# A change to a kernel

A Trainium2 kernel in raw Bass for eight cores. Each change is traced through the code before it is run; then its result is given, and at the end why.

## The inputs

From the reference program:

~~~python
kernel_name = 'mk_seq_postln_d1_jaxref_2048_18c506'
~~~

The reference program's inputs, by name, type and shape, before any split over the cores:

~~~text
L0_attn_x: float32 [2, 4096, 2048]
L0_attn_wq: float32 [2048, 2048]
L0_attn_wk: float32 [2048, 2048]
L0_attn_wv: float32 [2048, 2048]
L0_attn_wo: float32 [2048, 2048]
L0_attn_fq1_w: float32 [128, 128]
L0_attn_fq1_b: float32 [128]
L0_attn_fq2_w: float32 [128, 128]
L0_attn_fq2_b: float32 [128]
L0_attn_fk1_w: float32 [128, 128]
L0_attn_fk1_b: float32 [128]
L0_attn_fk2_w: float32 [128, 128]
L0_attn_fk2_b: float32 [128]
L0_attn_norm_w: float32 [128]
L0_ffn_W_g: float32 [8192, 2048]
L0_ffn_W_u: float32 [8192, 2048]
L0_ffn_W_d: float32 [2048, 8192]
~~~

## The kernel

This version passes the check below. Parts that the changes do not touch are left out, as marked.

~~~python
import contextlib
import numpy as np
import concourse.bass as bass
import concourse.mybir as mybir
from concourse.bass_utils import run_bass_kernel_spmd
F32 = mybir.dt.float32
BF16 = mybir.dt.bfloat16
AF = mybir.ActivationFunctionType
ALU = mybir.AluOpType
AX = mybir.AxisListType
H, DK, D, T, R, NCORE = 16, 128, 2048, 1024, 8192, 8
SCALE = float(DK) ** -0.5
G = 4
NCH = 8
OWN = 6
NT = G * NCH
MAGIC = 1.5 * 2.0 ** 23
NR = R // 128
RING = 5
PRING = 10
def jk(n, h):
    g, c = divmod(n, NCH)
    return 40 * g + (4 * c if c <= OWN else 32) + h
def jq(n, h):
    return jk(n, h) + 4
def nsu(g, i):
    return 13 * g + i
def build_nc():
    nc = bass.Bass("TRN2", target_bir_lowering=False)
    def din(name, shape):
        return nc.dram_tensor(name, shape, F32, kind="ExternalInput").ap()
# ... lines 32 to 37 left out
    wg = din("wg", [NR, 128, 2048])
    wu = din("wu", [NR, 128, 2048])
    wd = din("wd", [8, 4, 128, 4096])
    fw = din("fw", [4, 128, 128])
    cols = din("cols", [128, 5])
    out = nc.dram_tensor("out", [8, 128, D], F32, kind="ExternalOutput").ap()
    root = contextlib.ExitStack()
    with root:
        base = -(-nc.sbuf_base // 64) * 64
        def at(name, kib, ncols, dtype):
            return nc.alloc_sbuf_tensor_at(name, [128, ncols], dtype, offset=base + int(kib * 1024))
        PS = [root.enter_context(nc.psum_tensor(f"ps{i}", [128, 512], F32)) for i in range(8)]
        def sem(name):
            return root.enter_context(nc.semaphore(name))
# ... lines 52 to 60 left out
        st = [at(f"st{i}", 2.75 + 0.25 * i, 24, F32) for i in range(2)]
        mv = [at(f"mv{i}", 3.25 + 0.0625 * i, 2, F32) for i in range(2)]
        sd = [at(f"sd{i}", 3.375 + 0.0625 * i, 1, F32) for i in range(2)]
        rs = [at(f"rs{i}", 3.5 + 0.0625 * i, 1, F32) for i in range(2)]
# ... lines 65 to 71 left out
        nm = [at(f"nm{i}", 4.5 + 0.0625 * i, 1, F32) for i in range(2)]
        ox = at("ox", 6, 8 * 2048, BF16)
        oxv = ox[:, :].rearrange("p (t j c) -> p t j c", j=16, c=128)
        wkb = [at(f"wkb{h}", 38 + 4 * h, 2048, BF16) for h in range(4)]
        wvb = [at(f"wvb{q}", 54 + 4 * q, 2048, BF16) for q in range(4)]
        wqb = [at(f"wqb{h}", 70 + 4 * h, 2048, BF16) for h in range(4)]
        xs = [[at(f"xs{s}_{q}", 86 + 16 * s + 4 * q, 2048, BF16) for q in range(4)] for s in range(3)]
        kfm = [at(f"kfm{s}", 134 + 12 * s, 2048, BF16) for s in range(3)]
        ktm = [at(f"ktm{s}", 138 + 12 * s, 2048, BF16) for s in range(3)]
        vtm = [at(f"vtm{s}", 142 + 12 * s, 2048, BF16) for s in range(3)]
        q2 = [at(f"q2{s}", 170 + 4 * s, 2048, BF16) for s in range(2)]
        kb = [at(f"kb{s}", 178 + s, 512, BF16) for s in range(3)]
        t1 = [at(f"t1{s}", 181 + 2 * s, 512, F32) for s in range(2)]
        ms = [at(f"ms{s}", 185 + s, 512, BF16) for s in range(2)]
        sq = at("sq", 187, 512, F32)
        sbf = [at(f"sbf{s}", 189 + s, 512, BF16) for s in range(2)]
        orm = [at(f"orm{s}", 191 + s, 512, BF16) for s in range(2)]
        iot = at("iot", 194, 512, F32)
# ... lines 90 to 93 left out
        wo_at = [118, 86, 38, 54]
        wob = [at(f"wob{j}", wo_at[j // 4] + 4 * (j % 4), 2048, BF16) for j in range(H)]
        acc_at = [70, 78, 102, 110, 158, 134, 142, 150]
        acc = [at(f"acc{t}", acc_at[t], D, F32) for t in range(8)]
        tq = at("tq", 194, D, F32)
        qb = [at("qb0", 202, D, BF16), at("qb1", 166, D, BF16)]
        gu_at = [170, 178, 38, 46, 54]
        gb = [at(f"gb{s}", gu_at[s], 2048, BF16) for s in range(RING)]
        ub = [at(f"ub{s}", gu_at[s] + 4, 2048, BF16) for s in range(RING)]
        pr_at = [86 + 2 * s for s in range(8)] + [62, 64]
        pb = [at(f"pb{s}", pr_at[s], 1024, BF16) for s in range(PRING)]
        sg = [at(f"sg{s}", 66 + 2 * s, 512, F32) for s in range(2)]
        wd_at = [118, 126, 186, 194]
        db = [at(f"db{s}", wd_at[s], 4096, BF16) for s in range(4)]
        dbv = [t[:, :].rearrange("p (r o) -> p r o", o=512) for t in db]
        c_po = sem("c_po")
# ... lines 110 to 134 left out
        v_or = sem("v_or")
# ... lines 136 to 139 left out
        p_wo = sem("p_wo")
        v_u = sem("v_u")
# ... lines 142 to 148 left out
        a_t = sem("a_t")
        v_cl = sem("v_cl")
        v_q = sem("v_q")
        d_xq = [sem(f"d_xq{t}") for t in range(8)]
        d_g = [sem(f"d_g{s}") for s in range(RING)]
        d_u = [sem(f"d_u{s}") for s in range(RING)]
        d_d = [sem(f"d_d{s}") for s in range(4)]
        a_gs = sem("a_gs")
        a_us = sem("a_us")
        a_ds = sem("a_ds")
        p_g = sem("p_g")
        p_u = sem("p_u")
        a_g = sem("a_g")
        v_p = sem("v_p")
        p_d = sem("p_d")
        v_a = sem("v_a")
        v_n = sem("v_n")
        a_n = sem("a_n")
        d_out = sem("d_out")
        def ups(lo, hi):
            for rt in range(lo, hi):
                if rt < 3:
                    if rt == 0:
                        for half in range(2):
                            for r in range(3):
                                yield 3 * half + r, r, half
                    continue
                for half in range(2):
                    yield 2 * rt + half, rt, half
        def up_done(rt):
            return 3 + rt + 1 if rt < 3 else 2 * rt + 2
        block = root.enter_context(nc.Block())
        @block.tensor
        def _(e):
            def xq_(n, q):
                return xs[n % 3][q][:, :].rearrange("p (d t) -> p d t", t=512)
            def headchain(n, h, w, dsem, bank):
                g = n // NCH
                e.wait_ge(dsem[h], 16 * (g + 1))
# ... lines 188 to 350 left out
            def wo_last(tt):
                e.wait_ge(d_ot[tt % 2], 16 * ((24 + tt) // 2 + 1))
                for os_ in range(4):
                    wo_part(tt, os_, 12, 16)
# ... lines 355 to 377 left out
            def up(k, rt, half):
                s = rt % RING
                if k == 0:
                    for t in range(4):
                        e.wait_ge(d_xq[t], 16)
                if k == 3:
                    for t in range(4, 8):
                        e.wait_ge(d_xq[t], 16)
                for ps, ring, sg_, dn, pd in ((k % 2, gb, a_gs, a_g, p_g), (2 + k % 2, ub, a_us, v_p, p_u)):
                    w_ = ring[s][:, :].rearrange("p (d r) -> p d r", r=128)
                    e.wait_ge(sg_, rt + 1)
                    if k < 2:
                        e.wait_ge(v_u, 28 + ps + 1)
                    if k >= 2:
                        e.wait_ge(dn, k - 1)
                    for dt in range(16):
                        m = e.matmul(PS[ps][:, :], w_[:, dt, :], oxv[:, 4 * half:4 * half + 4, dt, :],
                                     start=(dt == 0), stop=(dt == 15))
                    m.then_inc(pd, 1)
            def down(rg, os_, tt, i):
                if i >= 4:
                    e.wait_ge(v_a, i - 3)
                for r in range(8):
                    m = e.matmul(PS[4 + i % 4][:, :], pb[(8 * rg + r) % PRING][:, tt * 128:(tt + 1) * 128],
                                 dbv[os_][:, r, :], start=(r == 0), stop=(r == 7))
                m.then_inc(p_d, 1)
            def down_group(rg):
                e.wait_ge(v_p, up_done(8 * rg + 7))
                if rg == 0:
                    e.wait_ge(v_or, 32)
                for a in range(32):
                    os_, tt = (a // 8, a % 8) if rg < 7 else (a % 4, a // 4)
                    e.wait_ge(a_ds, 4 * rg + os_ + 1)
                    down(rg, os_, tt, 32 * rg + a)
            for rg in range(8):
                for k, rt, half in ups(8 * rg + (1 if rg > 0 else 0), 8 * rg + 8):
                    up(k, rt, half)
                if rg < 7:
                    for k, rt, half in ups(8 * rg + 8, 8 * rg + 9):
                        up(k, rt, half)
                down_group(rg)
        @block.vector
        def _(e):
            def evac(j, bank):
                e.wait_ge(p_kq, j + 1)
                if j >= 3:
                    e.wait_ge(p_f2, j - 2)
                e.tensor_copy(kb[j % 3][:, :], PS[bank][:, :]).then_inc(v_kb, 1)
            def product(j, b2, dst):
                e.wait_ge(p_f2, j + 1)
                e.wait_ge(a_t1, j + 1)
                e.scalar_tensor_tensor(dst, PS[3][:, :], bc[:, b2:b2 + 1], t1[j % 2][:, :],
                                       op0=ALU.add, op1=ALU.mult).then_inc(v_pr, 1)
            def kproduct(n, h):
                if h == 0 and n >= 3:
# ... lines 433 to 547 left out
            SM = 5
            def stats(tt):
                r = tt % 2
                e.wait_ge(v_st, 4 * tt + 4)
                if tt >= 2:
                    e.wait_ge(a_sd, tt - 1)
                e.bn_aggr(mv[r][:, :], st[r][:, :]).then_inc(v_mv, 1)
            def quant1(tt):
                r = tt % 2
                b = SM * tt
                e.wait_ge(a_sd, tt + 1)
                if tt >= 2:
                    e.wait_ge(a_y, tt - 1)
                e.reciprocal(rs[r][:, :], sd[r][:, :]).then_inc(v_sm, 1)
                e.wait_ge(v_sm, b + 1)
                e.scalar_tensor_tensor(nm[r][:, :], mv[r][:, 0:1], -1.0, rs[r][:, :],
                                       op0=ALU.mult, op1=ALU.mult).then_inc(v_y, 1)
                if tt >= 2:
                    e.wait_ge(a_s2, tt - 1)
                e.tensor_scalar(vy[r][:, :], mv[r][:, 1:2], rs[r][:, :], rs[r][:, :],
                                op0=ALU.mult, op1=ALU.mult).then_inc(v_sm, 1)
                e.wait_ge(a_y, tt + 1)
                e.reduce_max(am[r][:, :], acc[tt][:, :], axis=AX.X,
                             apply_absolute_value=True).then_inc(v_sm, 1)
                e.wait_ge(v_sm, b + 3)
                e.reciprocal(ra[r][:, :], am[r][:, :]).then_inc(v_sm, 1)
                e.wait_ge(v_sm, b + 4)
                if tt >= 2:
                    e.wait_ge(a_t, tt - 1)
                e.tensor_scalar(qs[r][:, :], ra[r][:, :], 127.0, None, op0=ALU.mult).then_inc(v_sm, 1)
            def quant2(tt):
                r = tt % 2
                e.wait_ge(a_s2, tt + 1)
                e.reciprocal(rs2[r][:, :], sd2[r][:, :]).then_inc(v_cl, 1)
                e.wait_ge(v_cl, 3 * tt + 1)
                e.tensor_scalar(ds_[r][:, :], am[r][:, :], rs2[r][:, :], 1.0 / 127.0,
                                op0=ALU.mult, op1=ALU.mult).then_inc(v_cl, 1)
                e.wait_ge(a_t, tt + 1)
                e.tensor_scalar(tq[:, :], tq[:, :], MAGIC - 128.0, MAGIC + 127.0,
                                op0=ALU.max, op1=ALU.min).then_inc(v_cl, 1)
                e.wait_ge(v_cl, 3 * tt + 3)
                if tt >= 2:
                    e.wait_ge(d_xq[tt - 2], 16)
                e.tensor_scalar(qb[r][:, :], tq[:, :], MAGIC, ds_[r][:, :],
                                op0=ALU.subtract, op1=ALU.mult).then_inc(v_q, 1)
            for j in range(8, 12):
                wscale(j)
# ... lines 595 to 613 left out
            for tt in range(1, 8):
# ... lines 615 to 623 left out
                quant1(tt)
            quant2(7)
            def mul(k, rt, half):
                s = rt % PRING
                e.wait_ge(p_u, k + 1)
                e.wait_ge(a_g, k + 1)
                if rt >= PRING and half == 0:
                    e.wait_ge(p_d, 32 * ((rt - PRING) // 8 + 1))
                e.tensor_tensor(pb[s][:, half * 512:(half + 1) * 512], PS[2 + k % 2][:, :],
                                sg[k % 2][:, :], op=ALU.mult).then_inc(v_p, 1)
            def add(rg, os_, tt, i):
                o_ = acc[tt][:, os_ * 512:(os_ + 1) * 512]
                e.wait_ge(p_d, i + 1)
                e.tensor_tensor(o_, PS[4 + i % 4][:, :], o_, op=ALU.add).then_inc(v_a, 1)
            e.wait_ge(p_wo, 32)
            for rg in range(8):
                for k, rt, half in ups(8 * rg + (1 if rg > 0 else 0), 8 * rg + 8):
                    mul(k, rt, half)
                if rg < 7:
                    for k, rt, half in ups(8 * rg + 8, 8 * rg + 9):
                        mul(k, rt, half)
                if rg == 0:
                    e.wait_ge(a_t, 8)
                else:
                    e.wait_ge(v_a, 32 * rg)
                for a in range(32):
                    os_, tt = (a // 8, a % 8) if rg < 7 else (a % 4, a // 4)
                    add(rg, os_, tt, 32 * rg + a)
                    if rg == 7:
                        e.wait_ge(v_a, 32 * rg + a + 1)
                        if tt >= 2 and os_ == 0:
                            e.wait_ge(v_n, 7 * (tt - 2) + 5)
                        e.bn_stats(st[tt % 2][:, os_ * 6:(os_ + 1) * 6],
                                   acc[tt][:, os_ * 512:(os_ + 1) * 512]).then_inc(v_n, 1)
                        if os_ == 3:
                            r = tt % 2
                            b = 7 * tt
                            e.wait_ge(v_n, b + 4)
                            if tt >= 2:
                                e.wait_ge(a_n, 2 * (tt - 2) + 1)
                            e.bn_aggr(mv[r][:, :], st[r][:, :]).then_inc(v_n, 1)
                            e.wait_ge(a_n, 2 * tt + 1)
                            e.reciprocal(rs[r][:, :], sd[r][:, :]).then_inc(v_n, 1)
                            e.wait_ge(v_n, b + 6)
                            e.scalar_tensor_tensor(nm[r][:, :], mv[r][:, 0:1], -1.0, rs[r][:, :],
                                                   op0=ALU.mult, op1=ALU.mult).then_inc(v_n, 1)
                            if tt == 7:
                                e.tensor_scalar(acc[7][:, 0:1024], acc[7][:, 0:1024], mv[r][:, 0:1],
                                                rs[r][:, :], op0=ALU.subtract, op1=ALU.mult).then_inc(v_n, 1)
        @block.scalar
        def _(e):
            def bias1(j, b1, scale):
                e.wait_ge(p_f1, j + 1)
                if j >= 2:
                    e.wait_ge(v_pr, j - 1)
                e.activation(t1[j % 2][:, :], PS[2][:, :], AF.Identity, bias=bc[:, b1:b1 + 1],
                             scale=scale).then_inc(a_t1, 1)
            def kbias(n, h):
                bias1(jk(n, h), 2, 1.0)
            def qbias(n, h):
                bias1(jq(n, h), 0, SCALE)
# ... lines 685 to 715 left out
            def o_tail(g, i):
                square(g, i)
                roots(g, i)
                if i < 7:
                    cast(g, i + 1)
# ... lines 721 to 760 left out
            def dev(tt):
                r = tt % 2
                e.wait_ge(v_mv, tt + 1)
                e.activation(sd[r][:, :], mv[r][:, 1:2], AF.Sqrt, bias=eps5[:, :]).then_inc(a_sd, 1)
            def yrow(tt):
                r = tt % 2
                e.wait_ge(v_y, tt + 1)
                e.activation(acc[tt][:, :], acc[tt][:, :], AF.Identity, bias=nm[r][:, :],
                             scale=rs[r][:, :]).then_inc(a_y, 1)
            def dev2(tt):
                r = tt % 2
                e.wait_ge(v_sm, 5 * tt + 2)
                if tt >= 2:
                    e.wait_ge(v_cl, 3 * (tt - 2) + 1)
                e.activation(sd2[r][:, :], vy[r][:, :], AF.Sqrt, bias=eps8[:, :]).then_inc(a_s2, 1)
                e.wait_ge(v_sm, 5 * tt + 5)
                if tt > 0:
                    e.wait_ge(v_q, tt)
                e.activation(tq[:, :], acc[tt][:, :], AF.Identity, bias=mag[:, :],
                             scale=qs[r][:, :]).then_inc(a_t, 1)
            def signs(rt):
                s = rt % RING
                e.wait_ge(d_g[s], 16 * (rt // RING + 1))
                e.sign(gb[s][:, :], gb[s][:, :]).then_inc(a_gs, 1)
                e.wait_ge(d_u[s], 16 * (rt // RING + 1))
                e.sign(ub[s][:, :], ub[s][:, :]).then_inc(a_us, 1)
            def dsigns(k):
                e.wait_ge(d_d[k % 4], 16 * (k // 4 + 1))
                e.sign(db[k % 4][:, :], db[k % 4][:, :]).then_inc(a_ds, 1)
# ... lines 790 to 793 left out
            for tt in range(1, 8):
# ... lines 795 to 797 left out
                if tt in (4, 5):
                    signs(tt - 4)
            def silu(k):
                e.wait_ge(p_g, k + 1)
                if k >= 2:
                    e.wait_ge(v_p, k - 1)
                e.activation(sg[k % 2][:, :], PS[k % 2][:, :], AF.Silu).then_inc(a_g, 1)
            signs(2)
            for k in range(2 * NR):
                silu(k)
                if k % 2 == 1:
                    rt = (k - 1) // 2 + 3
                    if rt < NR:
                        signs(rt)
                    if (k // 2) % 2 == 0:
                        dsigns(k // 4)
            for tt in range(8):
                r = tt % 2
                e.wait_ge(v_n, 7 * tt + 5)
                e.activation(sd[r][:, :], mv[r][:, 1:2], AF.Sqrt, bias=eps5[:, :]).then_inc(a_n, 1)
                e.wait_ge(v_n, 7 * tt + 7)
                lo = 0 if tt < 7 else 1024
                e.activation(acc[tt][:, lo:], acc[tt][:, lo:], AF.Identity, bias=nm[r][:, :],
                             scale=rs[r][:, :]).then_inc(a_n, 1)
        @block.gpsimd
        def _(e):
            def load(dst, src, sem_):
                e.dma_start(out=dst, in_=src).then_inc(sem_, 16)
            def xload(n):
# ... lines 827 to 872 left out
            def woload(j):
                load(wob[j][:, :], wo[j], d_wo[j])
# ... lines 875 to 895 left out
            for s in range(2):
                e.wait_ge(d_ot[s], 256)
            e.wait_ge(v_or, 32)
            def guload(rt):
                s = rt % RING
                if rt >= RING:
                    o = rt - RING
                    k = 3 + o if o < 3 else 2 * o + 1
                    e.wait_ge(p_u, k + 1)
                load(gb[s][:, :], wg[rt], d_g[s])
                load(ub[s][:, :], wu[rt], d_u[s])
            def dload(k):
                rg, os_ = divmod(k, 4)
                if rg > 0:
                    e.wait_ge(p_d, 32 * (rg - 1) + 8 * (os_ + 1))
                load(db[os_][:, :], wd[rg, os_], d_d[os_])
            guload(0)
            guload(1)
            e.wait_ge(p_wo, 32)
            guload(2)
            for t in range(4, 8):
                e.wait_ge(d_xq[t], 16)
            guload(3)
            guload(4)
            e.wait_ge(v_q, 8)
            for k in range(4):
                dload(k)
            for rt in range(5, NR):
                guload(rt)
                rg, r = divmod(rt, 8)
                if rg > 0 and r >= 4:
                    dload(4 * rg + r - 4)
        @block.sync
        def _(e):
            def ktr(n):
                e.wait_ge(v_pr, jk(n, 3) + 1)
                if n >= 3:
                    g, c = divmod(n - 3, NCH)
                    if c < OWN:
                        e.wait_ge(p_su, nsu(g, c) + 1)
                    else:
                        e.wait_ge(p_su, nsu(g, 10 if c == OWN else 13))
                e.dma_start_transpose(out=ktm[n % 3][:, :].rearrange("p (b d) -> p b d", d=128),
                                      in_=kfm[n % 3][:, :]).then_inc(d_kt[n % 3], 16)
            def otr(g, i):
                k = 8 * g + i
                e.wait_ge(v_or, k + 1)
                e.dma_start_transpose(out=oxv[:, i, 4 * g:4 * g + 4, :],
                                      in_=orm[k % 2][:, :]).then_inc(d_ot[k % 2], 16)
            for n in range(NT):
                g, c = divmod(n, NCH)
                if c == 1 and g > 0:
                    otr(g - 1, 7)
                if c == 0 and g > 0:
                    otr(g - 1, 4)
                ktr(n)
                if c == 0 and g > 0:
                    otr(g - 1, 5)
                    otr(g - 1, 6)
                if c == 7:
                    for i in range(4):
                        otr(g, i)
            for i in range(4, 8):
                otr(3, i)
            for tt in range(8):
                e.wait_ge(v_q, tt + 1)
                e.wait_ge(p_wo, 4 * tt + 4)
                e.dma_start_transpose(out=oxv[:, tt, :, :], in_=qb[tt % 2][:, :]).then_inc(d_xq[tt], 16)
            for tt in range(7):
                e.wait_ge(a_n, 2 * tt + 2)
                e.dma_start(out=out[tt], in_=acc[tt][:, :]).then_inc(d_out, 16)
            e.wait_ge(v_n, 57)
            e.dma_start(out=out[7][:, 0:1024], in_=acc[7][:, 0:1024]).then_inc(d_out, 16)
            e.wait_ge(a_n, 16)
            e.dma_start(out=out[7][:, 1024:2048], in_=acc[7][:, 1024:2048]).then_inc(d_out, 16)
            e.wait_ge(d_out, 144)
    return nc
_NC_CACHE = None
def kernel(L0_attn_x, L0_attn_wq, L0_attn_wk, L0_attn_wv, L0_attn_wo,
# ... lines 975 to 977 left out
    def a32(a):
        return np.asarray(a, dtype=np.float32)
    def lay(a):
        return np.ascontiguousarray(a)
    def heads(w):
        w = a32(w)
        n = w.shape[0] // 128
        return lay(w.reshape(n, 128, 16, 128).transpose(0, 3, 2, 1)).reshape(n, 128, 2048)
    def quarters(w):
        w = a32(w)
        n = w.shape[0] // 512
        return lay(w.reshape(n, 512, 4, 4, 128).transpose(0, 2, 4, 3, 1)).reshape(n, 4, 128, 2048)
    x = a32(L0_attn_x)
    wd = a32(L0_ffn_W_d)
    ws = {
# ... lines 993 to 995 left out
        "wd": lay(wd.reshape(4, 512, 8, 8, 128).transpose(2, 0, 4, 3, 1)).reshape(8, 4, 128, 4096),
# ... lines 997 to 1011 left out
    if _NC_CACHE is None:
        _NC_CACHE = build_nc()
# ... lines 1014 to 1020 left out
~~~

## The check

Each version is built for the chip and then run in the instruction-level simulator with its race detector on. The run must end, and the outputs must be finite and agree with the reference within bounds. A version can fail by a data race, a semaphore race, a deadlock, NaN or inf, wrong values, a read of memory that it has not written, or a refusal by the build. The simulator fills memory that was never written with NaN and refuses most reads of bytes that still belong to an earlier tile.

## Change 1, to the kernel above

~~~diff
--- before.py
+++ after.py
@@ -5,6 +5,7 @@
 from concourse.bass_utils import run_bass_kernel_spmd
 F32 = mybir.dt.float32
 BF16 = mybir.dt.bfloat16
+F16 = mybir.dt.float16
 AF = mybir.ActivationFunctionType
 ALU = mybir.AluOpType
 AX = mybir.AxisListType
@@ -16,8 +17,7 @@
 NT = G * NCH
 MAGIC = 1.5 * 2.0 ** 23
 NR = R // 128
-RING = 5
-PRING = 10
+NU = NR
 def jk(n, h):
     g, c = divmod(n, NCH)
     return 40 * g + (4 * c if c <= OWN else 32) + h
@@ -37,7 +37,7 @@
     wo = din("wo", [H, 128, D])
     wg = din("wg", [NR, 128, 2048])
     wu = din("wu", [NR, 128, 2048])
-    wd = din("wd", [8, 4, 128, 4096])
+    wd = din("wd", [16, 4, 128, 2048])
     fw = din("fw", [4, 128, 128])
     cols = din("cols", [128, 5])
     out = nc.dram_tensor("out", [8, 128, D], F32, kind="ExternalOutput").ap()
@@ -70,42 +70,53 @@
         qs = [at(f"qs{i}", 4.25 + 0.0625 * i, 1, F32) for i in range(2)]
         ds_ = [at(f"ds{i}", 4.375 + 0.0625 * i, 1, F32) for i in range(2)]
         nm = [at(f"nm{i}", 4.5 + 0.0625 * i, 1, F32) for i in range(2)]
-        ox = at("ox", 6, 8 * 2048, BF16)
+        ox = at("ox", 5, 8 * 2048, BF16)
         oxv = ox[:, :].rearrange("p (t j c) -> p t j c", j=16, c=128)
-        wkb = [at(f"wkb{h}", 38 + 4 * h, 2048, BF16) for h in range(4)]
-        wvb = [at(f"wvb{q}", 54 + 4 * q, 2048, BF16) for q in range(4)]
-        wqb = [at(f"wqb{h}", 70 + 4 * h, 2048, BF16) for h in range(4)]
-        xs = [[at(f"xs{s}_{q}", 86 + 16 * s + 4 * q, 2048, BF16) for q in range(4)] for s in range(3)]
-        kfm = [at(f"kfm{s}", 134 + 12 * s, 2048, BF16) for s in range(3)]
-        ktm = [at(f"ktm{s}", 138 + 12 * s, 2048, BF16) for s in range(3)]
-        vtm = [at(f"vtm{s}", 142 + 12 * s, 2048, BF16) for s in range(3)]
-        q2 = [at(f"q2{s}", 170 + 4 * s, 2048, BF16) for s in range(2)]
-        kb = [at(f"kb{s}", 178 + s, 512, BF16) for s in range(3)]
-        t1 = [at(f"t1{s}", 181 + 2 * s, 512, F32) for s in range(2)]
-        ms = [at(f"ms{s}", 185 + s, 512, BF16) for s in range(2)]
-        sq = at("sq", 187, 512, F32)
-        sbf = [at(f"sbf{s}", 189 + s, 512, BF16) for s in range(2)]
-        orm = [at(f"orm{s}", 191 + s, 512, BF16) for s in range(2)]
-        iot = at("iot", 194, 512, F32)
+        xq = at("xq", 5, 8 * 2048, F16)
+        xqv = xq[:, :].rearrange("p (t j c) -> p t j c", j=16, c=128)
+        wkb = [at(f"wkb{h}", 37 + 4 * h, 2048, BF16) for h in range(4)]
+        wvb = [at(f"wvb{q}", 53 + 4 * q, 2048, BF16) for q in range(4)]
+        wqb = [at(f"wqb{h}", 69 + 4 * h, 2048, BF16) for h in range(4)]
+        xs = [[at(f"xs{s}_{q}", 85 + 16 * s + 4 * q, 2048, BF16) for q in range(4)] for s in range(3)]
+        kfm = [at(f"kfm{s}", 133 + 12 * s, 2048, BF16) for s in range(3)]
+        ktm = [at(f"ktm{s}", 137 + 12 * s, 2048, BF16) for s in range(3)]
+        vtm = [at(f"vtm{s}", 141 + 12 * s, 2048, BF16) for s in range(3)]
+        q2 = [at(f"q2{s}", 169 + 4 * s, 2048, BF16) for s in range(2)]
+        kb = [at(f"kb{s}", 177 + s, 512, BF16) for s in range(3)]
+        t1 = [at(f"t1{s}", 180 + 2 * s, 512, F32) for s in range(2)]
+        ms = [at(f"ms{s}", 184 + s, 512, BF16) for s in range(2)]
+        sq = at("sq", 186, 512, F32)
+        sbf = [at(f"sbf{s}", 188 + s, 512, BF16) for s in range(2)]
+        orm = [at(f"orm{s}", 190 + s, 512, BF16) for s in range(2)]
+        iot = at("iot", 193, 512, F32)
         kfv = [t[:, :].rearrange("p (h t c) -> p h t c", h=4, c=128) for t in kfm]
         ktv = [t[:, :].rearrange("p (h t d) -> p h t d", h=4, d=128) for t in ktm]
         vtv = [t[:, :].rearrange("p (t e) -> p t e", e=512) for t in vtm]
         q2v = [t[:, :].rearrange("p (h t c) -> p h t c", h=4, c=128) for t in q2]
-        wo_at = [118, 86, 38, 54]
+        wo_at = [117, 85, 37, 53]
         wob = [at(f"wob{j}", wo_at[j // 4] + 4 * (j % 4), 2048, BF16) for j in range(H)]
-        acc_at = [70, 78, 102, 110, 158, 134, 142, 150]
+        acc_at = [69, 77, 101, 109, 157, 133, 141, 149]
         acc = [at(f"acc{t}", acc_at[t], D, F32) for t in range(8)]
-        tq = at("tq", 194, D, F32)
-        qb = [at("qb0", 202, D, BF16), at("qb1", 166, D, BF16)]
-        gu_at = [170, 178, 38, 46, 54]
-        gb = [at(f"gb{s}", gu_at[s], 2048, BF16) for s in range(RING)]
-        ub = [at(f"ub{s}", gu_at[s] + 4, 2048, BF16) for s in range(RING)]
-        pr_at = [86 + 2 * s for s in range(8)] + [62, 64]
-        pb = [at(f"pb{s}", pr_at[s], 1024, BF16) for s in range(PRING)]
-        sg = [at(f"sg{s}", 66 + 2 * s, 512, F32) for s in range(2)]
-        wd_at = [118, 126, 186, 194]
-        db = [at(f"db{s}", wd_at[s], 4096, BF16) for s in range(4)]
+        tq = at("tq", 193, D, F32)
+        qb = [at("qb0", 201, D, F16), at("qb1", 165, D, F16)]
+        raw_at = [169, 177, 185]
+        rwb = [[at(f"rwb{s}_{a}", raw_at[s] + 4 * a, 2048, BF16) for a in range(2)] for s in range(3)]
+        rwh = [[at(f"rwh{s}_{a}", raw_at[s] + 4 * a, 2048, F16) for a in range(2)] for s in range(3)]
+        s_at = [117, 123]
+        S2 = [at(f"S2_{s}", s_at[s], 1024, F16) for s in range(2)]
+        S3 = [at(f"S3_{s}", s_at[s] + 2, 1024, F16) for s in range(2)]
+        S4 = [at(f"S4_{s}", s_at[s] + 4, 1024, F16) for s in range(2)]
+        TB = {i: at(f"T{i}", 37 + 8 * (i - 2), 4096, F16) for i in (2, 3, 4)}
+        TV = {i: t[:, :].rearrange("p (t j c) -> p t j c", j=8, c=128) for i, t in TB.items()}
+        cc = [[at(f"cc{u}_{i}", 85 + 8 * u + 2 * i, 512, F32) for i in range(4)] for u in range(2)]
+        pr_at = [0, 61, 63, 65, 67, 129, 131, 205]
+        pb = [at(f"pb{s}", pr_at[s], 1024, BF16) for s in range(8)]
+        wd_at = [193, 197, 201, 165]
+        db = [at(f"db{s}", wd_at[s], 2048, BF16) for s in range(4)]
+        de_at = [169, 173, 177, 181]
+        de = [at(f"de{s}", de_at[s], 2048, BF16) for s in range(4)]
         dbv = [t[:, :].rearrange("p (r o) -> p r o", o=512) for t in db]
+        dev_ = [t[:, :].rearrange("p (r o) -> p r o", o=512) for t in de]
         c_po = sem("c_po")
         c_dv = sem("c_dv")
         d_f = [sem(f"d_f{i}") for i in range(4)]
@@ -150,14 +161,16 @@
         v_cl = sem("v_cl")
         v_q = sem("v_q")
         d_xq = [sem(f"d_xq{t}") for t in range(8)]
-        d_g = [sem(f"d_g{s}") for s in range(RING)]
-        d_u = [sem(f"d_u{s}") for s in range(RING)]
+        d_r = [[sem(f"d_r{s}{a}") for a in range(2)] for s in range(3)]
         d_d = [sem(f"d_d{s}") for s in range(4)]
-        a_gs = sem("a_gs")
-        a_us = sem("a_us")
+        d_e = [sem(f"d_e{s}") for s in range(4)]
+        a_rs = sem("a_rs")
         a_ds = sem("a_ds")
-        p_g = sem("p_g")
-        p_u = sem("p_u")
+        v_S = sem("v_S")
+        v_T = sem("v_T")
+        p_P = [sem(f"p_P{i}") for i in range(8)]
+        a_c = {i: sem(f"a_c{i}") for i in (1, 5, 6, 7)}
+        v_c = [sem(f"v_c{i}") for i in range(4)]
         a_g = sem("a_g")
         v_p = sem("v_p")
         p_d = sem("p_d")
@@ -165,18 +178,10 @@
         v_n = sem("v_n")
         a_n = sem("a_n")
         d_out = sem("d_out")
-        def ups(lo, hi):
-            for rt in range(lo, hi):
-                if rt < 3:
-                    if rt == 0:
-                        for half in range(2):
-                            for r in range(3):
-                                yield 3 * half + r, r, half
-                    continue
-                for half in range(2):
-                    yield 2 * rt + half, rt, half
-        def up_done(rt):
-            return 3 + rt + 1 if rt < 3 else 2 * rt + 2
+        def banks(u):
+            return (4, 5, 6, 7) if u == 1 else (0, 1, 2, 3)
+        def chains(u):
+            return range(8 * (u - 4), 8 * (u - 3)) if 4 <= u < 60 else range(0)
         block = root.enter_context(nc.Block())
         @block.tensor
         def _(e):
@@ -375,47 +380,106 @@
                     if tt == 1 and os_ == 1:
                         OU(3, 7)
                 wo_last(tt)
-            def up(k, rt, half):
-                s = rt % RING
-                if k == 0:
-                    for t in range(4):
-                        e.wait_ge(d_xq[t], 16)
-                if k == 3:
-                    for t in range(4, 8):
-                        e.wait_ge(d_xq[t], 16)
-                for ps, ring, sg_, dn, pd in ((k % 2, gb, a_gs, a_g, p_g), (2 + k % 2, ub, a_us, v_p, p_u)):
-                    w_ = ring[s][:, :].rearrange("p (d r) -> p d r", r=128)
-                    e.wait_ge(sg_, rt + 1)
-                    if k < 2:
-                        e.wait_ge(v_u, 28 + ps + 1)
-                    if k >= 2:
-                        e.wait_ge(dn, k - 1)
-                    for dt in range(16):
-                        m = e.matmul(PS[ps][:, :], w_[:, dt, :], oxv[:, 4 * half:4 * half + 4, dt, :],
-                                     start=(dt == 0), stop=(dt == 15))
-                    m.then_inc(pd, 1)
-            def down(rg, os_, tt, i):
+            xb = {"11": xqv[:, 0:4, 0:8, :], "21": xqv[:, 0:4, 8:16, :], "22": xqv[:, 4:8, 8:16, :],
+                  "T1": xqv[:, 4:8, 0:8, :], "T2": TV[2], "T3": TV[3], "T4": TV[4]}
+            def prod(u, i, bank, w, x, start):
+                wv_ = w.rearrange("p (d r) -> p d r", r=128)
+                for dt in range(8):
+                    m = e.matmul(PS[bank][:, :], wv_[:, dt, :], x[:, :, dt, :],
+                                 start=(start and dt == 0), stop=(dt == 7), skip_group_check=True)
+                m.then_inc(p_P[i], 1)
+            def P1(u):
+                if u == 0:
+                    e.wait_ge(v_u, 29)
+                elif u > 1:
+                    e.wait_ge(a_c[7], u)
+                e.wait_ge(a_rs, 2 * u + 1)
+                prod(u, 1, banks(u)[0], rwh[u % 3][0][:, 0:1024], xb["11"], True)
+            def P5(u):
+                if u == 0:
+                    e.wait_ge(v_u, 32)
+                elif u > 1:
+                    e.wait_ge(v_c[1], u)
+                e.wait_ge(v_S, 4 * u + 2)
+                prod(u, 5, banks(u)[1], rwh[u % 3][1][:, 0:1024], xb["T1"], True)
+            def P2(u):
+                if u == 0:
+                    e.wait_ge(v_u, 31)
+                elif u > 1:
+                    e.wait_ge(v_c[0], u)
+                prod(u, 2, banks(u)[2], rwh[u % 3][0][:, 1024:2048], xb["21"], True)
+            def P6(u):
+                e.wait_ge(a_c[1], u + 1)
+                e.wait_ge(v_S, 4 * u + 3)
+                prod(u, 6, banks(u)[0], S2[u % 2][:, :], xb["T2"], False)
+            def P3(u):
+                e.wait_ge(a_c[5], u + 1)
+                e.wait_ge(v_S, 4 * u + 4)
+                prod(u, 3, banks(u)[1], S4[u % 2][:, :], xb["22"], False)
+            def P7(u):
+                e.wait_ge(a_c[6], u + 1)
+                prod(u, 7, banks(u)[0], S3[u % 2][:, :], xb["T3"], False)
+            def P4(u):
+                if u > 1:
+                    e.wait_ge(v_c[3], u)
+                prod(u, 4, banks(u)[3], rwh[u % 3][1][:, 1024:2048], xb["T4"], True)
+            def down(i):
+                q, tt = divmod(i, 8)
+                k, os_ = divmod(q, 4)
+                if tt == 0:
+                    e.wait_ge(a_ds, q + 1)
+                    e.wait_ge(v_p, 8 * k + 8)
                 if i >= 4:
                     e.wait_ge(v_a, i - 3)
+                for r in range(4):
+                    m = e.matmul(PS[4 + i % 4][:, :], pb[(4 * k + r) % 8][:, tt * 128:(tt + 1) * 128],
+                                 dbv[os_][:, r, :], start=(r == 0), stop=(r == 3))
+                m.then_inc(p_d, 1)
+            def down_last(a):
+                tt, os_ = divmod(a, 4)
+                i = 448 + a
+                if tt == 0:
+                    e.wait_ge(a_ds, 60 + os_ + 1)
+                e.wait_ge(v_a, i - 3)
                 for r in range(8):
-                    m = e.matmul(PS[4 + i % 4][:, :], pb[(8 * rg + r) % PRING][:, tt * 128:(tt + 1) * 128],
-                                 dbv[os_][:, r, :], start=(r == 0), stop=(r == 7))
+                    m = e.matmul(PS[4 + i % 4][:, :], pb[r][:, tt * 128:(tt + 1) * 128],
+                                 dbv[os_][:, r, :] if r < 4 else dev_[os_][:, r - 4, :],
+                                 start=(r == 0), stop=(r == 7))
                 m.then_inc(p_d, 1)
-            def down_group(rg):
-                e.wait_ge(v_p, up_done(8 * rg + 7))
-                if rg == 0:
-                    e.wait_ge(v_or, 32)
-                for a in range(32):
-                    os_, tt = (a // 8, a % 8) if rg < 7 else (a % 4, a // 4)
-                    e.wait_ge(a_ds, 4 * rg + os_ + 1)
-                    down(rg, os_, tt, 32 * rg + a)
-            for rg in range(8):
-                for k, rt, half in ups(8 * rg + (1 if rg > 0 else 0), 8 * rg + 8):
-                    up(k, rt, half)
-                if rg < 7:
-                    for k, rt, half in ups(8 * rg + 8, 8 * rg + 9):
-                        up(k, rt, half)
-                down_group(rg)
+            for t in range(4):
+                e.wait_ge(d_xq[t], 16)
+            P1(0)
+            P2(0)
+            e.wait_ge(v_or, 32)
+            P1(1)
+            P2(1)
+            e.wait_ge(v_T, 16)
+            for u in range(NU):
+                ch = chains(u)
+                if u > 1:
+                    P1(u)
+                P5(u)
+                for i in ch[0:1]:
+                    down(i)
+                if u > 1:
+                    P2(u)
+                for i in ch[1:2]:
+                    down(i)
+                P6(u)
+                for i in ch[2:3]:
+                    down(i)
+                P3(u)
+                for i in ch[3:4]:
+                    down(i)
+                P7(u)
+                for i in ch[4:6]:
+                    down(i)
+                P4(u)
+                for i in ch[6:8]:
+                    down(i)
+            e.wait_ge(v_p, 128)
+            for a in range(32):
+                down_last(a)
         @block.vector
         def _(e):
             def evac(j, bank):
@@ -575,6 +639,37 @@
                 if tt >= 2:
                     e.wait_ge(a_t, tt - 1)
                 e.tensor_scalar(qs[r][:, :], ra[r][:, :], 127.0, None, op0=ALU.mult).then_inc(v_sm, 1)
+            def tsums(t):
+                b11, b21 = xqv[:, t, 0:8, :], xqv[:, t, 8:16, :]
+                b12, b22 = xqv[:, t + 4, 0:8, :], xqv[:, t + 4, 8:16, :]
+                e.wait_ge(p_wo, 32)
+                e.wait_ge(d_xq[t], 16)
+                e.wait_ge(d_xq[t + 4], 16)
+                e.tensor_tensor(TV[3][:, t, :, :], b22, b12, op=ALU.subtract).then_inc(v_T, 1)
+                e.wait_ge(v_T, 4 * t + 1)
+                e.tensor_tensor(b12, b12, b11, op=ALU.subtract).then_inc(v_T, 1)
+                e.wait_ge(v_T, 4 * t + 2)
+                e.tensor_tensor(TV[2][:, t, :, :], b22, b12, op=ALU.subtract).then_inc(v_T, 1)
+                e.wait_ge(v_T, 4 * t + 3)
+                e.tensor_tensor(TV[4][:, t, :, :], TV[2][:, t, :, :], b21, op=ALU.subtract).then_inc(v_T, 1)
+            def S31(u):
+                s_, h_ = u % 2, rwh[u % 3]
+                e.wait_ge(a_rs, 2 * u + 2)
+                if u >= 2:
+                    e.wait_ge(p_P[4], u - 1)
+                e.tensor_tensor(S3[s_][:, :], h_[0][:, 0:1024], h_[1][:, 0:1024],
+                                op=ALU.subtract).then_inc(v_S, 1)
+                e.wait_ge(v_S, 4 * u + 1)
+                e.tensor_tensor(h_[1][:, 0:1024], h_[1][:, 0:1024], h_[1][:, 1024:2048],
+                                op=ALU.add).then_inc(v_S, 1)
+            def S24(u):
+                s_, h_ = u % 2, rwh[u % 3]
+                e.wait_ge(v_S, 4 * u + 2)
+                e.tensor_tensor(S2[s_][:, :], h_[1][:, 0:1024], h_[0][:, 0:1024],
+                                op=ALU.subtract).then_inc(v_S, 1)
+                e.wait_ge(v_S, 4 * u + 3)
+                e.tensor_tensor(S4[s_][:, :], h_[0][:, 1024:2048], S2[s_][:, :],
+                                op=ALU.subtract).then_inc(v_S, 1)
             def quant2(tt):
                 r = tt % 2
                 e.wait_ge(a_s2, tt + 1)
@@ -621,55 +716,101 @@
                 if tt == 7:
                     quant2(6)
                 stats(tt)
+                if tt == 7:
+                    tsums(0)
                 quant1(tt)
+            tsums(1)
             quant2(7)
-            def mul(k, rt, half):
-                s = rt % PRING
-                e.wait_ge(p_u, k + 1)
-                e.wait_ge(a_g, k + 1)
-                if rt >= PRING and half == 0:
-                    e.wait_ge(p_d, 32 * ((rt - PRING) // 8 + 1))
-                e.tensor_tensor(pb[s][:, half * 512:(half + 1) * 512], PS[2 + k % 2][:, :],
-                                sg[k % 2][:, :], op=ALU.mult).then_inc(v_p, 1)
-            def add(rg, os_, tt, i):
+            S31(0)
+            S24(0)
+            tsums(2)
+            tsums(3)
+            def block_c(u, i):
+                c_ = cc[u % 2][i]
+                bank = banks(u)
+                if i == 0:
+                    e.wait_ge(p_P[2], u + 1)
+                    e.wait_ge(a_c[1], u + 1)
+                    e.tensor_tensor(c_[:, :], PS[bank[2]][:, :], c_[:, :], op=ALU.add).then_inc(v_c[0], 1)
+                elif i == 1:
+                    e.wait_ge(p_P[3], u + 1)
+                    e.wait_ge(a_c[6], u + 1)
+                    e.tensor_tensor(c_[:, :], PS[bank[1]][:, :], c_[:, :], op=ALU.add).then_inc(v_c[1], 1)
+                elif i == 2:
+                    e.wait_ge(a_c[5], u + 1)
+                    e.wait_ge(a_c[7], u + 1)
+                    e.tensor_tensor(c_[:, :], cc[u % 2][3][:, :], c_[:, :], op=ALU.add).then_inc(v_c[2], 1)
+                else:
+                    e.wait_ge(p_P[4], u + 1)
+                    e.wait_ge(v_c[2], u + 1)
+                    e.tensor_tensor(c_[:, :], c_[:, :], PS[bank[3]][:, :], op=ALU.subtract).then_inc(v_c[3], 1)
+                if u % 2 == 1:
+                    m = u // 2
+                    row, half = ((0, 0), (0, 1), (1, 1), (1, 0))[i]
+                    rt = 2 * m + row
+                    e.wait_ge(v_c[i], u + 1)
+                    e.wait_ge(a_g, 4 * m + i + 1)
+                    if rt >= 8:
+                        e.wait_ge(p_d, 32 * (rt // 4 - 1))
+                    e.tensor_tensor(pb[rt % 8][:, half * 512:(half + 1) * 512], c_[:, :], cc[0][i][:, :],
+                                    op=ALU.mult).then_inc(v_p, 1)
+            def add(i):
+                q, tt = divmod(i, 8)
+                o_ = acc[tt][:, (q % 4) * 512:(q % 4 + 1) * 512]
+                e.wait_ge(p_d, i + 1)
+                if i >= 32 and i % 32 == 0:
+                    e.wait_ge(v_a, i)
+                e.tensor_tensor(o_, PS[4 + i % 4][:, :], o_, op=ALU.add).then_inc(v_a, 1)
+            def add_last(a):
+                tt, os_ = divmod(a, 4)
+                i = 448 + a
                 o_ = acc[tt][:, os_ * 512:(os_ + 1) * 512]
                 e.wait_ge(p_d, i + 1)
                 e.tensor_tensor(o_, PS[4 + i % 4][:, :], o_, op=ALU.add).then_inc(v_a, 1)
-            e.wait_ge(p_wo, 32)
-            for rg in range(8):
-                for k, rt, half in ups(8 * rg + (1 if rg > 0 else 0), 8 * rg + 8):
-                    mul(k, rt, half)
-                if rg < 7:
-                    for k, rt, half in ups(8 * rg + 8, 8 * rg + 9):
-                        mul(k, rt, half)
-                if rg == 0:
-                    e.wait_ge(a_t, 8)
-                else:
-                    e.wait_ge(v_a, 32 * rg)
-                for a in range(32):
-                    os_, tt = (a // 8, a % 8) if rg < 7 else (a % 4, a // 4)
-                    add(rg, os_, tt, 32 * rg + a)
-                    if rg == 7:
-                        e.wait_ge(v_a, 32 * rg + a + 1)
-                        if tt >= 2 and os_ == 0:
-                            e.wait_ge(v_n, 7 * (tt - 2) + 5)
-                        e.bn_stats(st[tt % 2][:, os_ * 6:(os_ + 1) * 6],
-                                   acc[tt][:, os_ * 512:(os_ + 1) * 512]).then_inc(v_n, 1)
-                        if os_ == 3:
-                            r = tt % 2
-                            b = 7 * tt
-                            e.wait_ge(v_n, b + 4)
-                            if tt >= 2:
-                                e.wait_ge(a_n, 2 * (tt - 2) + 1)
-                            e.bn_aggr(mv[r][:, :], st[r][:, :]).then_inc(v_n, 1)
-                            e.wait_ge(a_n, 2 * tt + 1)
-                            e.reciprocal(rs[r][:, :], sd[r][:, :]).then_inc(v_n, 1)
-                            e.wait_ge(v_n, b + 6)
-                            e.scalar_tensor_tensor(nm[r][:, :], mv[r][:, 0:1], -1.0, rs[r][:, :],
-                                                   op0=ALU.mult, op1=ALU.mult).then_inc(v_n, 1)
-                            if tt == 7:
-                                e.tensor_scalar(acc[7][:, 0:1024], acc[7][:, 0:1024], mv[r][:, 0:1],
-                                                rs[r][:, :], op0=ALU.subtract, op1=ALU.mult).then_inc(v_n, 1)
+                e.wait_ge(v_a, i + 1)
+                if tt >= 2 and os_ == 0:
+                    e.wait_ge(v_n, 7 * (tt - 2) + 5)
+                e.bn_stats(st[tt % 2][:, os_ * 6:(os_ + 1) * 6], o_).then_inc(v_n, 1)
+            def last_norm(tt):
+                r = tt % 2
+                b = 7 * tt
+                e.wait_ge(v_n, b + 4)
+                if tt >= 2:
+                    e.wait_ge(a_n, 2 * (tt - 2) + 1)
+                e.bn_aggr(mv[r][:, :], st[r][:, :]).then_inc(v_n, 1)
+                e.wait_ge(a_n, 2 * tt + 1)
+                e.reciprocal(rs[r][:, :], sd[r][:, :]).then_inc(v_n, 1)
+                e.wait_ge(v_n, b + 6)
+                e.scalar_tensor_tensor(nm[r][:, :], mv[r][:, 0:1], -1.0, rs[r][:, :],
+                                       op0=ALU.mult, op1=ALU.mult).then_inc(v_n, 1)
+                if tt == 7:
+                    e.tensor_scalar(acc[7][:, 0:1024], acc[7][:, 0:1024], mv[r][:, 0:1],
+                                    rs[r][:, :], op0=ALU.subtract, op1=ALU.mult).then_inc(v_n, 1)
+            e.wait_ge(a_t, 8)
+            for u in range(NU):
+                ch = chains(u)
+                if u + 1 < NU:
+                    S31(u + 1)
+                for i in ch[0:1]:
+                    add(i)
+                block_c(u, 0)
+                if u + 1 < NU:
+                    S24(u + 1)
+                for i in ch[1:3]:
+                    add(i)
+                block_c(u, 1)
+                for i in ch[3:4]:
+                    add(i)
+                block_c(u, 2)
+                for i in ch[4:6]:
+                    add(i)
+                block_c(u, 3)
+                for i in ch[6:8]:
+                    add(i)
+            for tt in range(8):
+                for os_ in range(4):
+                    add_last(4 * tt + os_)
+                last_norm(tt)
         @block.scalar
         def _(e):
             def bias1(j, b1, scale):
@@ -778,15 +919,16 @@
                     e.wait_ge(v_q, tt)
                 e.activation(tq[:, :], acc[tt][:, :], AF.Identity, bias=mag[:, :],
                              scale=qs[r][:, :]).then_inc(a_t, 1)
-            def signs(rt):
-                s = rt % RING
-                e.wait_ge(d_g[s], 16 * (rt // RING + 1))
-                e.sign(gb[s][:, :], gb[s][:, :]).then_inc(a_gs, 1)
-                e.wait_ge(d_u[s], 16 * (rt // RING + 1))
-                e.sign(ub[s][:, :], ub[s][:, :]).then_inc(a_us, 1)
-            def dsigns(k):
-                e.wait_ge(d_d[k % 4], 16 * (k // 4 + 1))
-                e.sign(db[k % 4][:, :], db[k % 4][:, :]).then_inc(a_ds, 1)
+            def sign(u, a):
+                s_ = u % 3
+                e.wait_ge(d_r[s_][a], 16 * (u // 3 + 1))
+                e.sign(rwh[s_][a][:, :], rwb[s_][a][:, :]).then_inc(a_rs, 1)
+            def dsign(q):
+                e.wait_ge(d_d[q % 4], 16 * (q // 4 + 1))
+                e.sign(db[q % 4][:, :], db[q % 4][:, :]).then_inc(a_ds, 1)
+            def esign(i):
+                e.wait_ge(d_e[i], 16)
+                e.sign(de[i][:, :], de[i][:, :]).then_inc(a_ds, 1)
             dev(0)
             o_tail(3, 7)
             yrow(0)
@@ -795,22 +937,42 @@
                 dev(tt)
                 yrow(tt)
                 dev2(tt)
-                if tt in (4, 5):
-                    signs(tt - 4)
-            def silu(k):
-                e.wait_ge(p_g, k + 1)
-                if k >= 2:
-                    e.wait_ge(v_p, k - 1)
-                e.activation(sg[k % 2][:, :], PS[k % 2][:, :], AF.Silu).then_inc(a_g, 1)
-            signs(2)
-            for k in range(2 * NR):
-                silu(k)
-                if k % 2 == 1:
-                    rt = (k - 1) // 2 + 3
-                    if rt < NR:
-                        signs(rt)
-                    if (k // 2) % 2 == 0:
-                        dsigns(k // 4)
+                if tt in (4, 5, 6):
+                    sign(tt - 4, 0)
+                    sign(tt - 4, 1)
+            def copy_c(u, i):
+                k = {1: 0, 5: 2, 6: 1, 7: 3}[i]
+                e.wait_ge(p_P[i], u + 1)
+                if u >= 2:
+                    e.wait_ge(v_p, 4 * (u // 2 - 1) + k + 1)
+                e.copy(cc[u % 2][k][:, :], PS[banks(u)[1 if i == 5 else 0]][:, :]).then_inc(a_c[i], 1)
+            def silu(u, k):
+                e.wait_ge(v_c[k], u + 1)
+                e.activation(cc[0][k][:, :], cc[0][k][:, :], AF.Silu).then_inc(a_g, 1)
+            for u in range(NU):
+                gate = u % 2 == 0
+                copy_c(u, 1)
+                copy_c(u, 5)
+                if gate:
+                    silu(u, 0)
+                if 2 <= u < 62:
+                    dsign(u - 2)
+                copy_c(u, 6)
+                if u >= 1 and u + 2 < NU:
+                    sign(u + 2, 0)
+                if gate:
+                    silu(u, 1)
+                copy_c(u, 7)
+                if gate:
+                    silu(u, 2)
+                if u >= 1 and u + 2 < NU:
+                    sign(u + 2, 1)
+                if u >= 62:
+                    esign(u - 62)
+                if gate:
+                    silu(u, 3)
+            esign(2)
+            esign(3)
             for tt in range(8):
                 r = tt % 2
                 e.wait_ge(v_n, 7 * tt + 5)
@@ -896,35 +1058,34 @@
             for s in range(2):
                 e.wait_ge(d_ot[s], 256)
             e.wait_ge(v_or, 32)
-            def guload(rt):
-                s = rt % RING
-                if rt >= RING:
-                    o = rt - RING
-                    k = 3 + o if o < 3 else 2 * o + 1
-                    e.wait_ge(p_u, k + 1)
-                load(gb[s][:, :], wg[rt], d_g[s])
-                load(ub[s][:, :], wu[rt], d_u[s])
-            def dload(k):
-                rg, os_ = divmod(k, 4)
-                if rg > 0:
-                    e.wait_ge(p_d, 32 * (rg - 1) + 8 * (os_ + 1))
-                load(db[os_][:, :], wd[rg, os_], d_d[os_])
-            guload(0)
-            guload(1)
-            e.wait_ge(p_wo, 32)
-            guload(2)
+            def uload(u):
+                w = wu if u % 2 else wg
+                for a in range(2):
+                    load(rwb[u % 3][a][:, :], w[2 * (u // 2) + a], d_r[u % 3][a])
+            def dload(q):
+                k, os_ = divmod(q, 4)
+                if q >= 4:
+                    e.wait_ge(p_d, 8 * (q - 3))
+                load(db[os_][:, :], wd[k, os_], d_d[os_])
+            for u in range(3):
+                uload(u)
+            e.wait_ge(v_q, 8)
             for t in range(4, 8):
                 e.wait_ge(d_xq[t], 16)
-            guload(3)
-            guload(4)
-            e.wait_ge(v_q, 8)
-            for k in range(4):
-                dload(k)
-            for rt in range(5, NR):
-                guload(rt)
-                rg, r = divmod(rt, 8)
-                if rg > 0 and r >= 4:
-                    dload(4 * rg + r - 4)
+            for u in range(3, NU):
+                e.wait_ge(p_P[4], u - 2)
+                uload(u)
+                if u == 3:
+                    for q in range(4):
+                        dload(q)
+                if 7 <= u < 63:
+                    dload(u - 3)
+            e.wait_ge(p_P[4], 61)
+            for i in range(2):
+                load(de[i][:, :], wd[15, i], d_e[i])
+            e.wait_ge(p_P[4], 62)
+            for i in range(2, 4):
+                load(de[i][:, :], wd[15, i], d_e[i])
         @block.sync
         def _(e):
             def ktr(n):
@@ -960,7 +1121,7 @@
             for tt in range(8):
                 e.wait_ge(v_q, tt + 1)
                 e.wait_ge(p_wo, 4 * tt + 4)
-                e.dma_start_transpose(out=oxv[:, tt, :, :], in_=qb[tt % 2][:, :]).then_inc(d_xq[tt], 16)
+                e.dma_start_transpose(out=xqv[:, tt, :, :], in_=qb[tt % 2][:, :]).then_inc(d_xq[tt], 16)
             for tt in range(7):
                 e.wait_ge(a_n, 2 * tt + 2)
                 e.dma_start(out=out[tt], in_=acc[tt][:, :]).then_inc(d_out, 16)
@@ -993,7 +1154,7 @@
         "wk": heads(L0_attn_wk), "wq": heads(L0_attn_wq), "wv": quarters(L0_attn_wv),
         "wo": lay(a32(L0_attn_wo).T).reshape(H, 128, D),
         "wg": heads(L0_ffn_W_g), "wu": heads(L0_ffn_W_u),
-        "wd": lay(wd.reshape(4, 512, 8, 8, 128).transpose(2, 0, 4, 3, 1)).reshape(8, 4, 128, 4096),
+        "wd": lay(wd.reshape(4, 512, 16, 4, 128).transpose(2, 0, 4, 3, 1)).reshape(16, 4, 128, 2048),
         "fw": lay(np.stack([a32(a).T for a in (L0_attn_fq1_w, L0_attn_fq2_w,
                                                L0_attn_fk1_w, L0_attn_fk2_w)])),
         "cols": lay(np.stack([a32(a) for a in (L0_attn_fq1_b, L0_attn_fq2_b, L0_attn_fk1_b,
~~~

### Trace

1. Diff in order.
 - Constants: `F16` added; `RING` and `PRING` replaced by `NU = NR`. `wd` becomes [16, 4, 128, 2048].
 - New names are `xq` (aliasing `ox`), `rwb`/`rwh`, `S2`..`S4`, `TB`, `cc`, eight `pb` slots, 4 KiB `db` slots and `de`.
 - Semaphores: `d_r`, `d_e`, `a_rs`, `v_S`, `v_T`, `p_P`, `a_c`, `v_c` replace the old gate/up ones.
 - Tensor: seven products per unit on `banks(u)`, down chains in `chains(u)`, then `down_last`.
 - Vector: `tsums`, `S31`, `S24`, `block_c`, `add`, `add_last`, `last_norm`.
 - Scalar: `sign`, `dsign`, `esign`, `copy_c`, `silu`.
 - GpSimd: `uload`, `dload`, `de` loads. Sync: transposes into `xqv`. Host: `wd` layout.

2. Constants. R = 8192, so NR = 64 and NU = 64, with u running 0..63. Weights: `w[2 * (u // 2) + a]` reaches 63, in range.

3. Space. The top is `pb[7]` at 205, 2 KiB long, ending at 207 KiB (211968 bytes) above `base`; `qb0` previously ended at 206 KiB. The Trainium skill gives about 208 KiB (212992 bytes) usable, which leaves 1024 bytes if `base` only covers the reserve. The value of `nc.sbuf_base` is not shown. `ox` now starts at 5 and the last printed small tile, `nm[1]`, lies below 4.625. Lines 52 to 60, which place the tables under 2.75 KiB where `pb[0]` lands, are left out.

4. Is the seven-product algebra right? With A11 = `rwh[0][0:1024]`, A12 the rest, A21 and A22 likewise, `S31` forms S3 = A11-A21 and S1 = A21+A22 in place; `S24` forms S2 = S1-A11 and S4 = A12-S2. `tsums` forms T3 = B22-B12, T1 = B12-B11, T2 = B22-T1, T4 = T2-B21. Bank 0 holds P1, then P1+P6, then that plus P7; bank 1 holds P5, then P5+P3. `block_c` yields P1+P2, P1+P6+P5+P3, P1+P6+P7+P5 and P1+P6+P7-P4, matched to (row, half) = (0,0), (0,1), (1,1), (1,0). All four quadrants are right. Sign sums are small integers, exact in fp16, and fp16 quantised values carry more mantissa than the former bf16.

5. PSUM reuse. For u = 0: bank 0 waits `v_u` 29, bank 2 waits 31, bank 1 waits 32, and bank 3 follows that on the same queue. For u = 1, banks 4 to 7 come after `e.wait_ge(v_or, 32)`. P6 waits `a_c[1]`, P7 waits `a_c[6]`, P3 waits `a_c[5]`, so no read overlaps an accumulation. P6 has `start` false and no other start hits its bank between, so the bits set by P1 stay. At u = 4, `down(0)`..`down(3)` enter banks 4..7, last read by unit 1; `v_p` ≥ 8 covers `block_c(3, 3)`, later on the vector queue. Closed.

6. Can the queues block one another? Vector at u = 2 runs `S31(3)`, needing `a_rs` 8; the scalar issues `sign(3, 1)` in its u = 1 pass, after `uload(3)`, which needs `p_P[4]` ≥ 1 from unit 0. At even u, `silu(u, 1)` waits `v_c[1]`, needing P3, whose waits are `a_c[5]` and `v_S`, both already issued. `tsums(0)` needs `d_xq[4]`, whose `quant2(4)` is earlier; `tsums(3)` needs `d_xq[7]` and stands after `quant2(7)`. No cycle appears.

7. Activation buffers and `pb`. `copy_c` at u = 2, k = 0 waits `v_p` ≥ 1, the product that read `cc[0][0]`; at u = 3 the same value guards `cc[1][0]`. For rt = 8, `p_d` ≥ 32 covers chains 0..31, the readers of `pb[0]`; for rt = 62 it is 448, all ordinary chains. `S3` is rewritten at u+1 after `p_P[4]` ≥ u, behind P7(u-1). TB and S writes come after `p_wo` 32, the last reader of those `wob` bytes.

8. Weight ring, first and middle trips. Slots 0..2 occupy 169-177, 177-185, 185-193. The first three loads follow `d_ot` 256 and `v_or` 32, which cover `orm`; remaining readers of `sq` and `sbf` are in left-out helpers. `uload(3)` waits `p_P[4]` ≥ 1, so slot 0 is free. `uload(30)` waits 28, so unit 27 is finished.

9. Down weights. `dload(4)` at u = 7 waits `p_d` ≥ 8, the readers of `db[0]`. `dload(59)` at u = 62 waits 448. `dsign` covers q = 0..59 and `esign` brings `a_ds` to 64, the count `down_last` needs.

10. End of the ring. Last passes: u = 61 uses slot 61 % 3 = 1, u = 62 uses slot 2, u = 63 uses slot 0. `uload(63)` waits `p_P[4]` ≥ 61 and writes `rwb[0][0]` at 169-173 and `rwb[0][1]` at 173-177. Directly after the loop:
 `e.wait_ge(p_P[4], 61)`
 `load(de[i][:, :], wd[15, i], d_e[i])` for i = 0, 1.
 `de_at` starts 169, 173. Is slot 0 free then? The wait is already met by the wait of `uload(63)`, so it adds nothing. It proves only that unit 60 finished; unit 63 has just been given the same bytes.

11. Does anything else order them? `uload(63)` signals `d_r[0][0]` and `d_r[0][1]`, which GpSimd never waits on. Both DMAs are issued from one queue, but the Trainium skill states that DMAs through the same engine are not ordered and only the completion semaphore orders them. The scalar's `sign(63, 0)` waits only for `d_r[0][0]`, then reads and writes 169-173; PE reads those signs in P1(63); none waits on `d_e`, and the `de` load waits on none of them. `esign(0)`, in the scalar's u = 62 pass, may likewise rewrite bytes which P1(63) needs. So two writes, and a write against reads, are unordered on every schedule. The later pair is sound: `de[2]` and `de[3]` at 177-185 wait for 62, covering unit 61 in slot 1.

12. Weighing. Algebra, bank guards, ring steady state and queue order close from printed lines. The final `de[0]`/`de[1]` loads collide with unit 63's weights in slot 0, with nothing ordering them, regardless of timing. Wrong values would follow from the same overlap, but the race detector should meet the unordered accesses first. The small space margin and hidden table offsets are weaker doubts. The forecast is a data race near the end of the run.

Verdict before the run: it fails with a data race (chance of passing: 4 in 100).

### Result

The version failed with a data race.

~~~text
RaceCondition: Single-core race (core 0)
WRITE(de0_200) without proper synchronization with prior op WRITE(rwb0_0_159) that updates d_r00 to 352, but this WRITE only waited on d_r00 >= 336. Both are SDMA packets (numbered per (queue, engine) ring, over the whole run, in the order their producers registered them): prior is packets on SWDGE queue 0 (qPoolDynamic) engines 0,1,2,3,4,5,6,7,8,9,10,11,12,13,14,15 (#391 on engine 0); current is packets on SWDGE queue 0 (qPoolDynamic) engines 0,1,2,3,4,5,6,7,8,9,10,11,12,13,14,15 (#393 on engine 0): same ring (engine 0), but no packet from #391 up to (not including) #393 carries DMB or WB, an [cut]
Prior Instruction I-23686 :  PL DMACopy out=[dt.bfloat16@rwb0_0_159_set:[[2048, 128], [1, 2048]]] in=[dt.float32@wu_set+16252928:[[2048, 128], [1, 2048]]] queue=qPoolDynamic mode=Copy oob_is_err=True cce_op=AluOpType.bypass single_packet=False ant_dge_precooked=False  update:S[d_r00]+=16
Current Instruction I-23689 :  PL DMACopy out=[dt.bfloat16@de0_200_set:[[2048, 128], [1, 2048]]] in=[dt.float32@wd_set+15728640:[[2048, 128], [1, 2048]]] queue=qPoolDynamic mode=Copy oob_is_err=True cce_op=AluOpType.bypass single_packet=False ant_dge_precooked=False  update:S[d_e0]+=16
~~~

## Trying a fix

Steps 10 and 11 found it: `rwb0_0` is unit 63's slot 0 load (`d_r00` to 352), `de0` the write at the same 169 that waited only for 336. Slots 1 and 2 retire after units 61 and 62, so `de` needs those slots and counts 62 and 63.

~~~diff
--- before.py
+++ after.py
@@ -114,5 +114,5 @@
         wd_at = [193, 197, 201, 165]
         db = [at(f"db{s}", wd_at[s], 2048, BF16) for s in range(4)]
-        de_at = [169, 173, 177, 181]
+        de_at = [177, 181, 185, 189]
         de = [at(f"de{s}", de_at[s], 2048, BF16) for s in range(4)]
         dbv = [t[:, :].rearrange("p (r o) -> p r o", o=512) for t in db]
@@ -1081,8 +1081,8 @@
                 if 7 <= u < 63:
                     dload(u - 3)
-            e.wait_ge(p_P[4], 61)
+            e.wait_ge(p_P[4], 62)
             for i in range(2):
                 load(de[i][:, :], wd[15, i], d_e[i])
-            e.wait_ge(p_P[4], 62)
+            e.wait_ge(p_P[4], 63)
             for i in range(2, 4):
                 load(de[i][:, :], wd[15, i], d_e[i])
~~~

The four `de` tiles fill 177-193, below `db[0]` at 193, after the last readers of slots 1 and 2. `esign(0)` now needs P4(61), which needs nothing from the scalar's u = 62 pass; `esign(2)` needs P4(62), also free of later scalar work. No cycle appears. `a_ds` still ends at 64 and `v_p` at 128. What remains is the untested tail and the final values, including fp16 rounding; a pass is likely. Chance of passing: 89 in 100.

The patched version passed the check.

The check passed, which confirms the new `de` places, both waits and the tail behind them in the simulator; the patched version was not run on a chip. It cures the fault. The `de` loads each wait for one unit more than before. Leaving `de[2]`, `de[3]` at 177 and putting only the first pair at 185 behind a wait for 63 should serve too by the printed waits, but it was not run. No hunk was tested alone.

## Why change 1 failed

The Trainium skill's DMA page gives the rule: two DMAs on one queue do not order their writes, and only a full completion count, waited for directly or through a chain of waits, does. Before the change no such pair existed: the `db` tiles, at 118, 126, 186 and 194, shared no bytes with the `gb`/`ub` ring, and each reload waited on `p_d`.

A chip would be harmed: `de` bytes may replace unit 63's weights before `sign(63, 0)` reads them.

The trace in hindsight. The forecast before the run was right, and steps 10 and 11 decided the case.

The patched version changes only `de_at` and the two waits, so its pass in the simulator settles step 12's doubts about the space margin and the hidden table offsets there. It also supports steps 4 to 9, whose algebra, bank guards and queue order it keeps.

Step 3 left `nc.sbuf_base` and the tables beside `pb[0]` open because they are not printed. Step 6 took `quant2(4)` as earlier, and that call lies in left-out lines.

To carry over. When a buffer is laid over a ring slot at the end of a loop, work out which trip uses that slot last, and check that the guarding wait counts that trip's readers rather than those of the trip before. Two loads on one DMA queue do not order each other's writes.
